# A change to a kernel

A Trainium2 kernel in raw Bass. Each change is traced through the code before it is run; then its result is given, and at the end why.

## The inputs

From the reference program:

~~~python
kernel_name = 'mk_recurrent_d1_jaxref_r8_3ea9d3'
~~~

The reference program's inputs, by name, type and shape:

~~~text
L0_attn_x: float32 [4, 512, 128]
L0_attn_Wq: float32 [8, 128, 128]
L0_attn_Wk: float32 [8, 128, 128]
L0_attn_Wv: float32 [8, 128, 128]
L0_ffn_ln_g: float32 [128]
L0_ffn_ln_b: float32 [128]
L0_ffn_w_qkv: float32 [3072, 128]
L0_ffn_w_lo: float32 [128, 1024]
L0_ffn_rt_q: float32 [2, 128]
L0_ffn_rt_kv: float32 [2, 128]
L0_ffn_qnorm_g: float32 [2, 128]
L0_ffn_cnorm_g: float32 [2, 128]
L0_ffn_null_kv: float32 [2, 2, 16, 1, 64]
L0_ffn_w_q: float32 [2, 1024, 128]
L0_ffn_w_kv: float32 [2, 2048, 128]
L0_ffn_w_out: float32 [2, 128, 1024]
~~~

## The kernel

This version passes the check below. Parts that the changes do not touch are left out, as marked.

~~~python
from contextlib import ExitStack
import numpy as np
import concourse.bass as bass
from concourse import mybir
P = 128
B, N, D = 4, 512, 128
BLK = N // P
NB = B * BLK
HA = 8
DH = 64
H = 16
PAIRS = H // 2
W = 64
NW = N // W
ON_ACT = (3, 4)
WQ = NW - 1
G = 2
NQ, NKV = 32, 128
# ... lines 19 to 22 left out
Q_ROWS = WQ * B * G
Q_AT = 64
NEG = -1.0e30
# ... lines 26 to 28 left out
SCALE = DH**-0.5
UNITS = 4
# ... lines 31 to 39 left out
def shape_constants():
    f = np.float32
    c = {}
    c["ident"] = np.eye(P, dtype=f)
    i = np.arange(P)
    c["causal"] = ((i[:, None] <= i[None, :]) / f(N)).astype(f)
# ... lines 46 to 58 stand in the diff
    for g in range(G):
        for b in range(B):
# ... lines 61 to 63 left out
            for w in range(WQ):
# ... lines 65 to 67 left out
                odd = (w + 1) % 2
# ... lines 69 to 78 left out
def build(nc, dram, out):
    ctx = ExitStack()
    with ctx:
        def sb(name, shape, dt=F32):
            return ctx.enter_context(nc.sbuf_tensor(name, shape, dt))
        def sem(name):
            return ctx.enter_context(nc.semaphore(name))
# ... lines 86 to 89 left out
        sT = sb("sT", [P, B, N])
        loc = sb("loc", [P, B, N])
        ident = sb("ident", [P, P])
# ... lines 93 to 102 stand in the diff
        eps = sb("eps", [P, 2, NITER])
        iota = sb("iota", [P, P])
        own = sb("own", [P, H])
# ... lines 106 to 112 left out
        rtq = sb("rtq", [P, G])
# ... lines 114 to 120 stand in the diff
        RE = sb("RE", [P, CTX])
# ... lines 122 to 130 left out
        qrow_t = sb("qrow_t", [P, Q_ROWS])
# ... lines 132 to 140 stand in the diff
            names = "abcd"[:len(shape)]
            v = region[:, at:at + size]
            if len(shape) == 1:
                return v, at + size
            spec = f"p ({' '.join(names)}) -> p {' '.join(names)}"
            return v.rearrange(spec, **{n: s for n, s in zip(names, shape)}), at + size
# ... lines 147 to 169 stand in the diff
        routed_weights = o
        cq, o = part(stage, o, [G * PAIRS, D])
        ck, o = part(stage, o, [G * PAIRS, D])
# ... lines 173 to 182 left out
        vN, o = part(stage, o, [2, BLK, D])
        simA, o = part(stage, o, [2, 3, N])
        assert o <= before_routed, o
# ... lines 186 to 201 stand in the diff
        assert o <= STAGE, o
# ... lines 203 to 214 stand in the diff
        oT, o = part(stage, o, [B, BLK, G, W])
        OHS, o = part(stage, o, [2, BLK, P])
        oN, o = part(stage, o, [2, BLK, D])
# ... lines 218 to 237 left out
        ps = ctx.enter_context(nc.psum_tensor("ps", [P, 8, N], F32))
# ... lines 239 to 255 left out
        prep_out = sem("prep_out")
        prep_in = sem("prep_in")
        w_out = sem("w_out")
        w_in = sem("w_in")
# ... lines 260 to 271 left out
        pv_done = sem("pv_done")
# ... lines 273 to 275 left out
        roped = sem("roped")
        rot_in = sem("rot_in")
# ... lines 278 to 284 stand in the diff
        pT_out = sem("pT_out")
# ... lines 286 to 296 stand in the diff
        qsel_out = sem("qsel_out")
# ... lines 298 to 332 left out
        def at_least(eng, s, n):
            if not isinstance(n, int) or n > 0:
                eng.wait_ge(s, n)
        def sweep(eng, n, body):
            body(0, True, False)
            with eng.Fori(1, n - 1) as i:
                body(i, False, False)
            body(n - 1, False, True)
# ... lines 341 to 348 left out
        A_STEPS = [[(m, m * P, m * P, (m + 1) * P) for m in range(BLK)],
# ... lines 350 to 357 stand in the diff
            xv = dram["x"].rearrange("b (k p) d -> p (b k) d", p=P)
# ... lines 359 to 362 left out
            sp.dma_start(ident[:], dram["ident"]).then_inc(s_ident, 16)
            sp.dma_start(bv, dram["bv"]).then_inc(s_wb, 16)
            sp.dma_start(bo, dram["bo"]).then_inc(s_wb, 16)
# ... lines 366 to 385 left out
        def _(pool):
# ... lines 387 to 407 left out
            for i, t in enumerate((nkb, nvb)):
                for hf in range(2):
                    rows = slice(hf * DH, (hf + 1) * DH)
                    pool.drain()
                    for g in range(G):
                        flat = t[rows, g].rearrange("p a b -> p (a b)")
                        last = pool.tensor_copy(flat[:, hf::H + 2], nkv[rows, i, g, :])
            last.then_inc(s_null, 1)
            pool.drain()
            pool.memset(zerob[:], 0.0)
            pool.tensor_copy(windowb[:], windowf[:]).then_inc(s_bf, 1)
            pool.wait_ge(prep_in, J_GA + 2)
            def head(h):
                at_least(pool, y_out, 4 * h)
# ... lines 422 to 446 stand in the diff
                for j in range(BLK):
                    for g in range(G):
                        r = g * B + b
# ... lines 450 to 466 stand in the diff
                col = (k + 1 - KV_W0) * G * B + g * B
                pool.tensor_copy(kvcol[:, k % 2, :].unsqueeze(2), kvcode[:, :, bass.ds(b + col, 1)])
                pool.drain()
                for c in range((k + 3) // 2):
                    rows = min(P, W * (k + 2) - c * P)
# ... lines 472 to 478 left out
            def sequence(g, b, it, before):
# ... lines 480 to 482 left out
                src = qsel[:, g, bass.ds(b, 1), NQ:].rearrange("p o (w q) -> p (o w) q", q=NQ)
                for r in range(4):
                    c = pool.tensor_copy(qrep[:, :, r, :], src)
                c.then_inc(rep_in, 1)
# ... lines 487 to 493 stand in the diff
                pool.wait_ge(y_ready, b + 1)
                pool.wait_ge(ft_in, 3 * b + 3)
                pool.tensor_tensor(sN[:, b % 2].rearrange("p j n -> p (j n)"),
                                   sN[:, b % 2].rearrange("p j n -> p (j n)"),
                                   yN[:, b % 2].rearrange("p j n -> p (j n)"), ALU.mult).then_inc(sy_ready, 1)
        @block.tensor
        def _(pe):
            def bank(i, n=1):
                return ps[:, i] if n == 1 else ps[:, i:i + n]
            def job(k):
                at_least(pe, prep_in, k - 3)
                return bank(4 + k % 4)
            def product(to, j, lhs, rhs):
                for k in range(4):
                    h = 8 * (j // 2) + 2 * k + j % 2
                    rows = slice(DH * (h % 2), DH * (h % 2 + 1))
                    t = pe.matmul(to[:, k * D:(k + 1) * D], lhs[rows, h // 2, :], rhs[rows, h // 2, :],
                                  start=True, stop=True)
                return t
            pe.wait_ge(s_wa, 32)
            for j in range(2):
                to = job(J_GA + j)
                for k in range(4):
                    t = pe.matmul(to[:, k * D:(k + 1) * D], aq[:, 4 * j + k, :], ak[:, 4 * j + k, :],
# ... lines 518 to 526 stand in the diff
                for k in range(BLK):
                    t = pe.transpose(to[:, k * P:(k + 1) * P], xn[:, b * BLK + k, :], ident[:])
                t.then_inc(prep_out, 1)
            for b in range(B):
                to = job(J_XLNT + b)
# ... lines 532 to 534 left out
                t.then_inc(prep_out, 1)
            pe.wait_ge(prep_in, J_XNT + B)
# ... lines 537 to 541 left out
            for w in range(WQ):
                for b in range(B):
                    t = pe.matmul(ps[Q_AT:Q_AT + Q_ROWS, 1, 0:W], RTq[:, w * B + b, :],
# ... lines 545 to 558 stand in the diff
            pe.wait_ge(s_bf, 1)
            for b in range(B):
                pe.matmul(bank(b), identb[:], zerob[:], start=True, stop=False)
            def a_y(h, b, jobs=0):
# ... lines 563 to 565 left out
                if jobs:
                    pe.wait_ge(w_in, jobs)
# ... lines 568 to 598 left out
            def weights(job, prior):
# ... lines 600 to 614 left out
                else:
                    t = product(bank(7), job - W_W2C, cv, co)
# ... lines 617 to 630 stand in the diff
            def head(h, first, last):
                for b in range(UNITS):
                    nh, nb = (h, b + 1) if b < UNITS - 1 else (h + 1, 0)
                    more = not (last and b == UNITS - 1)
                    at = 2 * b + (0 if first else W_W2C)
# ... lines 636 to 643 left out
                    if jobs and not more:
# ... lines 645 to 651 stand in the diff
                    if more and jobs:
# ... lines 653 to 670 left out
            for c in range(4):
                n = min(P, CTX - c * P)
                pe.transpose(ps[0:n, 4, c * KV_ROWS:(c + 1) * KV_ROWS], RE[0:KV_ROWS, c * P:c * P + n],
# ... lines 674 to 771 stand in the diff
                    at_least(pe, oh_in, it * 5 + k)
                n = 1 if k == 0 else (k + 3) // 2
                for c in range(n):
                    rows = P if k == 0 else min(P, W * (k + 2) - c * P)
# ... lines 776 to 833 left out
            def project(g, it, part):
# ... lines 835 to 839 left out
                if part == 1:
                    pe.wait_ge(pnT_in, it + 1)
                    pe.matmul(ps[:, 0, 0:WQ * NQ], NV[:, g, :], pnT[:], start=False, stop=True).then_inc(cout_out, 1)
            def sequence(g, b, it, before):
# ... lines 844 to 849 left out
                expand(g, b, it, 1)
# ... lines 851 to 857 stand in the diff
                    mix(pit, 4)
                expand(g, b, it, 3)
# ... lines 860 to 872 stand in the diff
                expand(g, b, it, 7)
# ... lines 874 to 881 stand in the diff
                scores(it, 1)
                turn(it, 2)
# ... lines 884 to 890 stand in the diff
                    null_probs(pit)
# ... lines 892 to 947 left out
        def _(act):
# ... lines 949 to 952 left out
            act.activation(rs3[:, 0, :], tmp3[:, 0, :], ACT.Exp, scale=-0.5).then_inc(s_ln, 1)
            def job(k):
                act.wait_ge(prep_out, k + 1)
                return ps[:, 4 + k % 4, :]
            def evacuate(j0, n, to):
                for j in range(n):
                    act.activation(to[:, 4 * j:4 * j + 4, :], job(j0 + j).rearrange("p (a b) -> p a b", b=D),
                                   ACT.Copy).then_inc(prep_in, 1)
# ... lines 961 to 984 stand in the diff
                if not first:
                    act.wait_ge(r_u, i)
                act.activation(RE[:], rmask[:] if first else RU[:], ACT.Exp, scale=eps[:, 0, bass.ds(i, 1)],
                               accum_out=rsum[:])
                act.drain()
                act.activation(rln[:], rsum[:], ACT.Ln, scale=rinvk[:, 0:1]).then_inc(r_l, 1)
            def a_y(h, b):
                act.wait_ge(y_out, 4 * h + b + 1)
                act.activation(yT[:, b % 2, :], ps[:, 7, :], ACT.Copy).then_inc(y_in, 1)
# ... lines 994 to 1030 left out
                head(h, steps=True)
# ... lines 1032 to 1076 stand in the diff
            def turned(it, k):
                act.wait_ge(xt_out, it * 6 + k + 1)
                act.activation(XT[:, k % 2, :], ps[:, 4, P:2 * P], ACT.Copy).then_inc(xt_in, 1)
            def expanded(g, it, s):
                act.wait_ge(u_out, it * 8 + s + 1)
                act.activation(U[:, :, 2 * s:2 * s + 2, :].rearrange("p w h q -> p h w q"),
                               ps[:, 0, 0:2 * WQ * NQ].rearrange("p (h w q) -> p h w q", h=2, q=NQ),
                               ACT.Copy, scale=cgs[:, g:g + 1]).then_inc(u_act, 1)
# ... lines 1085 to 1100 left out
            def projected(g, b, it):
                act.wait_ge(cout_out, it + 1)
                act.activation(oT[:, bass.ds(b, 1), 0, g, NQ:].rearrange("p o s -> p (o s)"), ps[:, 0, 0:NQ], ACT.Copy)
                act.activation(oT[:, bass.ds(b, 1), 1:, g, :].rearrange("p o j s -> p (o j) s"),
                               ps[:, 0, NQ:WQ * NQ].rearrange("p (j s) -> p j s", s=W),
                               ACT.Copy).then_inc(cout_in, 1)
            def sequence(g, b, it, before):
                if before:
# ... lines 1109 to 1130 stand in the diff
                probs(it, 1)
# ... lines 1132 to 1178 left out
        def _(dve):
# ... lines 1180 to 1302 left out
            exponents()
# ... lines 1304 to 1328 stand in the diff
            dve.drain()
# ... lines 1330 to 1334 left out
            dve.tensor_copy(qcode[:, 0, :], qrow_t[:, 0:gb])
# ... lines 1336 to 1342 stand in the diff
            dve.drain()
# ... lines 1344 to 1395 stand in the diff
                dve.tensor_scalar(U[:, :, 2 * s:2 * s + 2, :].rearrange("p w h q -> p h w q"),
                                  ps[:, 1, 0:2 * WQ * NQ].rearrange("p (h w q) -> p h w q", h=2, q=NQ),
                                  cgs[:, g:g + 1], None, ALU.mult).then_inc(u_dve, 1)
# ... lines 1399 to 1434 left out
            def spread_null(it):
# ... lines 1436 to 1439 left out
                dve.tensor_tensor(pn16[:], pnall[:].unsqueeze(2).broadcast_to([P, WQ * 4, 4]),
                                  own[:, 0:4].unsqueeze(1).broadcast_to([P, WQ * 4, 4]),
                                  ALU.mult).then_inc(pn16_in, 1)
            def null_turned(it):
                dve.wait_ge(pnT_out, it + 1)
                dve.tensor_copy(pnT[:], ps[0:H, 1, 256:256 + WQ * NQ]).then_inc(pnT_in, 1)
            def sequence(g, b, it, before):
                expanded(g, it, 1)
                if before:
# ... lines 1449 to 1464 stand in the diff
# ... lines 1465 to 1512 left out
    rows = lambda w: w.reshape(PAIRS, P, D).transpose(1, 0, 2)
# ... lines 1514 to 1536 left out
~~~

## The check

Each version is built for the chip and then run in the instruction-level simulator with its race detector on. The run must end, and the outputs must be finite and agree with the reference within bounds. A version can fail by a data race, a semaphore race, a deadlock, NaN or inf, wrong values, a read of memory that it has not written, or a refusal by the build. The simulator fills memory that was never written with NaN and refuses most reads of bytes that still belong to an earlier tile.

## Change 1, to the kernel above

~~~diff
--- before.py
+++ after.py
@@ -46,13 +46,16 @@
     inv = (f(1.0) / np.power(f(10000.0), np.arange(0, DH, 2, dtype=f) / f(DH))).astype(f)
     ang = (np.arange(N, dtype=f)[:, None] * inv[None, :]).astype(f)
     cos, sin = np.cos(ang).astype(f), np.sin(ang).astype(f)
-    by_block = lambda t: t.reshape(BLK, P, -1).transpose(1, 0, 2).copy()
-    c["cos"] = by_block(np.concatenate([cos, cos], 1))
-    c["sin"] = by_block(np.concatenate([-sin, sin], 1))
-    q, k = np.arange(P)[:, None] % W, np.arange(P)[None, :]
-    first = np.where(k <= q, 0.0, NEG)
-    later = np.where((k >= q) & (k - W <= q), 0.0, NEG)
-    c["window"] = np.concatenate([first] + [later] * 4, 1).astype(f)
+    by_block = lambda t: t.reshape(BLK, P, -1).transpose(1, 0, 2)
+    both = lambda t: np.stack([by_block(t) * f(SCALE), by_block(t)], 2)
+    c["cos"] = both(np.concatenate([cos, cos], 1))
+    c["sin"] = both(np.concatenate([-sin, sin], 1))
+    q, odd = np.arange(P)[:, None] % W, np.arange(P)[:, None] // W == 1
+    col = np.arange(BLK * P)[None, :]
+    k, i, late = col % W, col // P, col % P // W == 1
+    own = late == odd
+    see = np.where(own, k <= q, k >= q) & ~(~odd & late & (i == 0))
+    c["window"] = np.where(see, 0.0, NEG).astype(f)
     rmask = np.zeros((P, CTX), f)
     rinvk = np.ones((P, 1), f)
     half = np.zeros((P, 3), f)
@@ -93,10 +96,10 @@
         identb = sb("identb", [P, P], BF16)
         causal = sb("causal", [P, P])
         zerob = sb("zerob", [P, N], BF16)
-        cos = sb("cos", [P, BLK, DH])
-        sin = sb("sin", [P, BLK, DH])
-        windowf = sb("windowf", [P, 5 * P])
-        windowb = sb("windowb", [P, 5 * P], BF16)
+        cos = sb("cos", [P, BLK, 2, DH])
+        sin = sb("sin", [P, BLK, 2, DH])
+        windowf = sb("windowf", [P, BLK * P])
+        windowb = sb("windowb", [P, BLK * P], BF16)
         rmask = sb("rmask", [P, CTX])
         rinvk = sb("rinvk", [P, 1])
         half = sb("half", [P, 3])
@@ -114,7 +117,6 @@
         rtk = sb("rtk", [P, G])
         NK = sb("NK", [P, G, H])
         NV = sb("NV", [H, G, D])
-        wscr = sb("wscr", [P, 2, D])
         gscr = sb("gscr", [P, D])
         RS = sb("RS", [P, CTX])
         RU = sb("RU", [P, CTX])
@@ -132,9 +134,9 @@
         qcode = sb("qcode", [P, BLK, G * B])
         rcount = sb("rcount", [P, BLK, G * B])
         rcnt = sb("rcnt", [P, BLK, B])
-        EARLY = 14080
+        EARLY = 14848
         early = sb("early", [P, EARLY])
-        STAGE = 14720
+        STAGE = 13824
         stage = sb("stage", [P, STAGE])
         def part(region, at, shape):
             size = int(np.prod(shape))
@@ -147,23 +149,23 @@
         o = 0
         xnT, o = part(early, o, [B, N])
         xlnT, o = part(early, o, [B, N])
-        xln, o = part(early, o, [B * 7, D])
-        early_of_projections = o
         wqk, o = part(early, o, [PAIRS, 2 * P])
-        W2B, o = part(early, o, [H, D])
+        wv, o = part(early, o, [PAIRS, P])
+        bo, o = part(early, o, [PAIRS, D])
         dead_in_b = o
         GA, o = part(early, o, [HA, D])
         wvT, o = part(early, o, [HA, D])
+        after_b = o
         assert o <= EARLY, o
         o = 0
         xn = sT[:].rearrange("p b (k d) -> p (b k) d", d=D)
         xh2 = loc[:].rearrange("p b (k d) -> p (b k) d", d=D)
         bv, o = part(stage, o, [PAIRS, D])
-        bo, o = part(stage, o, [PAIRS, D])
         aq, o = part(stage, o, [HA, D])
         ak, o = part(stage, o, [HA, D])
         RTk, o = part(stage, o, [B, KV_ROWS])
         RTq, o = part(stage, o, [WQ * B, Q_ROWS])
+        o = 5120
         before_routed = o
         nkb, o = part(stage, o, [G, PAIRS, H])
         nvb, o = part(stage, o, [G, PAIRS, H])
@@ -186,16 +188,17 @@
         end_of_a = o
         o = 0
         pB, o = part(stage, o, [2, NW, P])
-        pTB, o = part(stage, o, [2, NW, P])
-        kT, o = part(stage, o, [N])
-        o = end_of_a
-        qbd, o = part(stage, o, [NW, P])
-        assert o <= routed_weights, o
+        pTB, o = part(stage, o, [NW, P])
+        kT, o = part(stage, o, [2, BLK, W])
+        qT, o = part(stage, o, [N])
+        vS, o = part(stage, o, [2, BLK, P])
+        assert o <= before_routed, o
         o = routed_weights
-        r1, o = part(stage, o, [2, BLK, 4, DH])
-        r2, o = part(stage, o, [2, BLK, 4, DH])
+        r1, o = part(stage, o, [2, 2 * BLK, 2, DH])
+        r2, o = part(stage, o, [2, 2 * BLK, 2, DH])
         rot, o = part(stage, o, [2, BLK, 2 * P])
-        axB, o = part(stage, o, [2, NW, P])
+        axB, o = part(stage, o, [N])
+        vB, o = part(stage, o, [2, BLK, P])
         nmB = sb("nmB", [P, 2, NW])
         rsB = sb("rsB", [P, 2, NW])
         riB = sb("riB", [P, NW])
@@ -203,12 +206,12 @@
         o = 0
         qsel, o = part(early, o, [G, B, 2 * P])
         pC, o = part(early, o, [3, 4, P])
-        axC, o = part(early, o, [H, WQ, NQ])
+        U, o = part(early, o, [WQ, H, NQ])
+        assert o <= dead_in_b - PAIRS * D, o
+        OHQ, o = part(early, dead_in_b, [NB, P])
+        assert o <= after_b, o
+        axC, o = part(early, after_b, [H, WQ, NQ])
         pTC, o = part(early, o, [2, 4 * P])
-        assert o >= early_of_projections, o
-        U, o = part(early, o, [WQ, H, NQ])
-        assert o <= dead_in_b, o
-        OHQ, o = part(early, dead_in_b, [NB, P])
         assert o <= EARLY, o
         o = 0
         ntmp, o = part(stage, o, [WQ, H])
@@ -278,7 +281,11 @@
         qkT_out = sem("qkT_out")
         qT_in = sem("qT_in")
         kT_in = sem("kT_in")
-        sim_out = sem("sim_out")
+        sim_out = [sem("sim_a"), sem("sim_b")]
+        vB_out = sem("vB_out")
+        vB_in = sem("vB_in")
+        vS_zero = sem("vS_zero")
+        vS_in = sem("vS_in")
         max_in = sem("max_in")
         exp_in = sem("exp_in")
         norm_in = sem("norm_in")
@@ -286,11 +293,8 @@
         pT_in = sem("pT_in")
         ax_out = sem("ax_out")
         ax_in = sem("ax_in")
-        w2_loaded = sem("w2_loaded")
         out_out = sem("out_out")
         loc_in = sem("loc_in")
-        loc_zero = sem("loc_zero")
-        qbd_zero = sem("qbd_zero")
         code_out = sem("code_out")
         qcode_in = sem("qcode_in")
         ohq_in = sem("ohq_in")
@@ -350,8 +354,9 @@
                    [(0, 0, P, N), (2, 3 * P, 3 * P, N)],
                    [(1, 0, 2 * P, N)]]
         block = ctx.enter_context(nc.Block())
-        J_GA, J_W2B, J_XNT, J_XLNT, J_XLN, J_END = 0, 2, 6, 10, 14, 21
+        J_GA, J_WV, J_XNT, J_XLNT, J_END = 0, 2, 4, 8, 12
         STEP_HEADS = NITER // UNITS
+        NU = B * PAIRS
         W_NULL, W_W2C = 2 * UNITS, 2 * UNITS + 1
         @block.sync
         def _(sp):
@@ -422,25 +427,25 @@
                 pool.tensor_copy(gscr[:], GA[:, h, :]).then_inc(g_loaded, 1)
             head(0)
             head(1)
-            pool.wait_ge(w_in, W_NULL + 1)
-            pool.memset(qbd, 0.0).then_inc(qbd_zero, 1)
-            pool.wait_ge(prep_in, J_END)
-            pool.memset(loc[:], 0.0).then_inc(loc_zero, 1)
             with pool.Fori(2, HA) as h:
                 head(h)
             pool.wait_ge(w_in, W_W2C + 8)
-            def add(p, b, ahead):
-                u = 4 * p + b + ahead
-                k = (b + ahead) % 2
+            def add(u):
                 pool.wait_ge(roped, u + 1)
-                at_least(pool, qkT_out, u - 1)
-                pool.tensor_tensor(rot[:, k].rearrange("p a b -> p (a b)"),
-                                   r1[:, k].rearrange("p a b c -> p (a b c)"),
-                                   r2[:, k].rearrange("p a b c -> p (a b c)"), ALU.add).then_inc(rot_in, 1)
-            def w2_load(p):
-                if not isinstance(p, int) or p > 0:
-                    pool.wait_ge(out_out, 4 * p)
-                pool.tensor_copy(wscr[:], W2B[:, bass.ts(p, 2), :]).then_inc(w2_loaded, 1)
+                if u >= 2:
+                    pool.wait_ge(qkT_out, u - 1)
+                    pool.wait_ge(norm_in, 2 * (u - 1))
+                pool.tensor_tensor(rot[:, u % 2].rearrange("p a b -> p (a b)"),
+                                   r1[:, u % 2].rearrange("p a b c -> p (a b c)"),
+                                   r2[:, u % 2].rearrange("p a b c -> p (a b c)"), ALU.add).then_inc(rot_in, 1)
+            def shifted(u):
+                pool.wait_ge(vB_in, u + 1)
+                if u >= 2:
+                    pool.wait_ge(ax_out, 2 * (u - 1))
+                pool.tensor_copy(vS[0:W, u % 2], vB[0:W, u % 2])
+                pool.drain()
+                pool.tensor_copy(vS[W:P, u % 2, 1:BLK], vB[W:P, u % 2, 0:BLK - 1]).then_inc(vS_in, 1)
+                pool.drain()
             def pick_columns(b):
                 if b == 0:
                     pool.wait_ge(qcode_in, 1)
@@ -450,17 +455,19 @@
                         t = pool.tensor_scalar(OHQ[:, b * BLK + j, g * W:(g + 1) * W], iota[:, 0:W],
                                                qcode[:, j, r:r + 1], None, ALU.is_equal)
                 t.then_inc(ohq_in, 1)
-            add(0, 0, 0)
-            add(0, 0, 1)
-            def pair(p, first, last):
-                for b in range(UNITS):
-                    if not (last and b >= 2):
-                        add(p, b, 2)
-                    if b == 0:
-                        w2_load(p)
-                    if first:
-                        pick_columns(b)
-            sweep(pool, PAIRS, pair)
+            pool.wait_ge(pv_done, B)
+            pool.memset(vS[W:P, :, 0, :], 0.0).then_inc(vS_zero, 1)
+            pool.drain()
+            add(0)
+            add(1)
+            shifted(0)
+            for u in range(NU):
+                if u + 2 < NU:
+                    add(u + 2)
+                if u < B:
+                    pick_columns(u)
+                if u + 1 < NU:
+                    shifted(u + 1)
             pool.wait_ge(qsel_in, B)
             def onehots(g, b, it, k):
                 at_least(pool, gx_out, it * 6 + k - 1)
@@ -487,7 +494,7 @@
                 for k in range(3, 6):
                     onehots(g, b, it, k)
                     if k == 3 and not before:
-                        pool.wait_ge(loc_in, UNITS * PAIRS)
+                        pool.wait_ge(loc_in, B)
                         pool.memset(oT[:], 0.0).then_inc(oT_zero, 1)
             sequences(pool, sequence)
             for b in range(B):
@@ -518,9 +525,12 @@
                                   start=True, stop=True)
                 t.then_inc(prep_out, 1)
             pe.wait_ge(s_wb, 32)
-            for j in range(4):
-                product(job(J_W2B + j), j, bv, bo).then_inc(prep_out, 1)
             pe.wait_ge(s_ident, 16)
+            for j in range(2):
+                to = job(J_WV + j)
+                for k in range(4):
+                    t = pe.transpose(to[:, k * P:(k + 1) * P], bv[:, 4 * j + k, :], ident[:])
+                t.then_inc(prep_out, 1)
             for b in range(B):
                 to = job(J_XNT + b)
                 pe.wait_ge(s_xn, b + 1)
@@ -545,14 +555,6 @@
                                   xnT[:, b, W * (w + 1):W * (w + 2)],
                                   start=(w == 0 and b == 0), stop=(w == WQ - 1 and b == B - 1))
             t.then_inc(logits, 1)
-            for j in range(7):
-                to = job(J_XLN + j)
-                for k in range(4):
-                    b, w = divmod(4 * j + k, 7)
-                    if k == 0:
-                        pe.wait_ge(prep_in, J_XLNT + 1 + (4 * j + 3) // 7)
-                    t = pe.transpose(to[:, k * P:(k + 1) * P], xlnT[:, b, W * w:W * w + P], ident[:])
-                t.then_inc(prep_out, 1)
             pe.wait_ge(prep_in, J_END)
             pe.wait_ge(r_start, 1)
             pe.wait_ge(s_wv, 16)
@@ -617,14 +619,14 @@
                 t.then_inc(w_out, 1)
             def close(b):
                 pe.matmul(bank(b), identb[:], zerob[:], start=False, stop=True).then_inc(pv_done, 1)
-            def b_project(p, b, ahead):
-                u = 4 * p + b + ahead
-                at_least(pe, roped, u)
-                q, c = (p, b + ahead) if b + ahead < UNITS else (p + 1, b + ahead - UNITS)
+            def b_project(u):
+                b, p = divmod(u, PAIRS)
+                if u > 0:
+                    pe.wait_ge(roped, u)
                 to = ps[:, 0:2].rearrange("p k (a n) -> p (k a) n", a=2)
                 for k in range(BLK):
-                    t = pe.matmul(to[:, k, :], xlnT[:, c, k * P:(k + 1) * P],
-                                  wqk[:, bass.ds(q, 1), :].rearrange("p o n -> p (o n)"), start=True, stop=True)
+                    t = pe.matmul(to[:, k, :], xlnT[:, b, k * P:(k + 1) * P], wqk[:, p, :],
+                                  start=True, stop=True)
                 t.then_inc(qk_out, 1)
             a_y(0, 0)
             a_v(0, 0)
@@ -645,7 +647,7 @@
                         weights(jobs[0], prior=4 * h + b + 1)
                         pe.wait_ge(s_wqk, 16)
                         pe.wait_ge(sT_in, 2)
-                        b_project(0, 0, 0)
+                        b_project(0)
                     if more:
                         a_y(nh, nb, at if jobs and b > 0 else 0 if first else W_NULL + 1)
                     a_scores(h, b, 1)
@@ -674,98 +676,110 @@
                              ident[0:KV_ROWS, 0:KV_ROWS])
             rows = slice(Q_AT, Q_AT + Q_ROWS)
             pe.transpose(ps[:, 5, 0:Q_ROWS], qhalf[rows, :], ident[rows, rows]).then_inc(code_out, 1)
-            def b_turn(p, b, ahead):
-                u = 4 * p + b + ahead
-                k = (b + ahead) % 2
+            def b_turn(u):
                 pe.wait_ge(rot_in, u + 1)
-                at_least(pe, pT_in, u - 1)
+                if u >= 2:
+                    pe.wait_ge(pT_in, u - 1)
                 for i in range(2):
                     for t4 in range(BLK):
-                        t = pe.transpose(ps[:, 2 + i, t4 * P:(t4 + 1) * P], rot[:, k, t4, i * P:(i + 1) * P],
+                        t = pe.transpose(ps[:, 2 + i, t4 * P:(t4 + 1) * P], rot[:, u % 2, t4, i * P:(i + 1) * P],
                                          ident[:])
                 t.then_inc(qkT_out, 1)
-            def b_scores(p, b):
-                u = 4 * p + b
-                pe.wait_ge(qT_in, 2 * u + 2)
+            def b_values(u):
+                b, p = divmod(u, PAIRS)
+                if u >= 1:
+                    pe.wait_ge(vB_in, u)
+                if u >= 2:
+                    pe.wait_ge(ax_in, u - 1)
+                for k in range(BLK):
+                    t = pe.matmul(ps[:, 6, k * P:(k + 1) * P], xlnT[:, b, k * P:(k + 1) * P],
+                                  wv[:, p, :], start=True, stop=True)
+                t.then_inc(vB_out, 1)
+            def b_scores(u):
+                if u > 0:
+                    pe.wait_ge(exp_in, 2 * u)
+                for h in range(2):
+                    pe.matmul(bank(4 + h), identb[:], windowb[:], start=True, stop=True)
+                pe.wait_ge(qT_in, u + 1)
                 pe.wait_ge(kT_in, u + 1)
-                for i in range(2):
-                    at_least(pe, exp_in, 2 * u + i - 1)
-                    for k in range(4):
-                        w = 4 * i + k
-                        at = W * max(w - 1, 0)
-                        pe.matmul(ps[:, 4 + i, k * P:(k + 1) * P], qbd[:, w, :], kT[:, at:at + P],
-                                  start=(k == 0), stop=False)
-                    pe.matmul(bank(4 + i), identb[:], windowb[:, i * P:i * P + N], start=False,
-                              stop=True).then_inc(sim_out, 1)
-            def b_turn_probs(p, b, ahead_turned):
-                u = 4 * p + b
-                for w in range(NW):
-                    if w % 4 == 0:
-                        pe.wait_ge(norm_in, 2 * u + 1 + w // 4)
-                        if ahead_turned and w == 0:
-                            pe.wait_ge(qT_in, 2 * u + 4)
-                        elif ahead_turned:
-                            pe.wait_ge(kT_in, u + 2)
-                    t = pe.transpose(ps[:, 2 + w // 4, (w % 4) * P:(w % 4 + 1) * P], pB[:, b % 2, w, :], ident[:])
+                flat = kT.rearrange("p r i t -> p (r i t)")
+                for i in range(BLK):
+                    for h, odd in ((0, 0), (1, 1), (0, 1), (1, 0)):
+                        rows = slice(DH * h, DH * (h + 1))
+                        w = 2 * i + odd
+                        if odd or i == 0:
+                            keys = kT[rows, :, i, :]
+                        else:
+                            keys = flat[rows, W * i:W * (i + 4)].rearrange("p (c t) -> p c t", t=W)[:, 0:4:3, :]
+                        to = ps[W * odd:W * (odd + 1), 4 + h, i * P:(i + 1) * P]
+                        t = pe.matmul(to.rearrange("p (c t) -> p c t", t=W), qT[rows, W * w:W * (w + 1)], keys,
+                                      start=False, stop=True, skip_group_check=True)
+                        if i == BLK - 1:
+                            t.then_inc(sim_out[h], 1)
+            def b_turn_probs(u):
+                for h in range(2):
+                    pe.wait_ge(norm_in, 2 * u + h + 1)
+                    for i in range(BLK):
+                        t = pe.transpose(ps[:, 2 + h, i * P:(i + 1) * P], pB[:, u % 2, BLK * h + i, :], ident[:])
                 t.then_inc(pT_out, 1)
-            def b_mix(p, b, i):
-                u = 4 * p + b
+            def b_mix(u):
                 pe.wait_ge(pT_in, u + 1)
-                at_least(pe, ax_in, 2 * u + i)
-                for k in range(4):
-                    w = 4 * i + k
-                    t = pe.matmul(ps[:, 6, k * P:(k + 1) * P], xln[:, b * 7 + max(w - 1, 0), :],
-                                  pTB[:, b % 2, w, :], start=True, stop=True)
-                t.then_inc(ax_out, 1)
-            def b_out(p, b, i):
-                u = 4 * p + b
-                if i == 0:
-                    pe.wait_ge(w2_loaded, p + 1)
-                    at_least(pe, loc_in, u)
-                pe.wait_ge(ax_in, 2 * u + i + 1)
-                for hf in range(2):
-                    t = pe.matmul(ps[:, 7, i * N // 2:(i + 1) * N // 2].rearrange("p (w q) -> p w q", q=W),
-                                  wscr[:, hf, :], axB[:, b % 2, 4 * i:4 * i + 4, hf * W:(hf + 1) * W],
-                                  start=(hf == 0), stop=(hf == 1))
-                if i == 1:
+                pe.wait_ge(vS_in, u + 1)
+                pe.wait_ge(vB_in, min(u + 2, NU))
+                for i in range(BLK):
+                    for odd in range(2):
+                        w = 2 * i + odd
+                        for h in range(2):
+                            rows = slice(DH * h, DH * (h + 1))
+                            t = pe.matmul(ps[rows, 6, W * w:W * (w + 1)], (vB if odd else vS)[:, u % 2, i, rows],
+                                          pTB[:, BLK * h + i, W * odd:W * (odd + 1)], start=True, stop=True)
+                            if w == NW - 1:
+                                t.then_inc(ax_out, 1)
+            def b_out(u):
+                b, p = divmod(u, PAIRS)
+                if p == 0 and b > 0:
+                    pe.wait_ge(loc_in, b)
+                pe.wait_ge(ax_in, u + 1)
+                t = pe.matmul(bank(7), bo[:, p, :], axB, start=(p == 0), stop=(p == PAIRS - 1))
+                if p == PAIRS - 1:
                     t.then_inc(out_out, 1)
             def pick_queries(b):
                 pe.wait_ge(ohq_in, b + 1)
                 if b < 2:
-                    pe.wait_ge(roped, UNITS * PAIRS)
+                    pe.wait_ge(roped, NU)
                 else:
                     pe.wait_ge(qsel_in, b - 1)
                 for j in range(BLK):
                     t = pe.matmul(ps[:, b % 2, j * P:(j + 1) * P], xhat[:, b * BLK + j, :],
                                   OHQ[:, b * BLK + j, :], start=True, stop=True)
                 t.then_inc(qsel_out, 1)
-            b_project(0, 0, 1)
+            b_project(1)
+            b_values(0)
             pe.wait_ge(sT_in, B)
-            b_turn(0, 0, 0)
+            b_turn(0)
             pe.wait_ge(qcode_in, 1)
-            def pair(p, first, last):
-                for b in range(UNITS):
-                    before = (p, b - 1) if b > 0 else (None if first else (p - 1, UNITS - 1))
-                    b_scores(p, b)
-                    turned = not (last and b == UNITS - 1)
-                    if not (last and b >= 2):
-                        b_project(p, b, 2)
-                    if before:
-                        b_mix(*before, 0)
-                    if last and b >= 2:
-                        pick_queries(2 * b - 4)
-                        pick_queries(2 * b - 3)
-                    if turned:
-                        b_turn(p, b, 1)
-                    if before:
-                        b_mix(*before, 1)
-                        b_out(*before, 0)
-                        b_out(*before, 1)
-                    if turned:
-                        b_turn_probs(p, b, turned)
-            sweep(pe, PAIRS, pair)
-            end = (PAIRS - 1, UNITS - 1)
-            pe.wait_ge(exp_in, 2 * UNITS * PAIRS)
+            pe.wait_ge(w_in, W_W2C + 8)
+            pe.wait_ge(vS_zero, 1)
+            for u in range(NU):
+                b_scores(u)
+                if u > 0:
+                    b_turn_probs(u - 1)
+                if u + 2 < NU:
+                    b_project(u + 2)
+                else:
+                    at = 2 * (u + 2 - NU)
+                    pick_queries(at)
+                    pick_queries(at + 1)
+                if u > 0:
+                    b_mix(u - 1)
+                if u + 1 < NU:
+                    b_turn(u + 1)
+                if u > 0:
+                    b_out(u - 1)
+                if u + 1 < NU:
+                    b_values(u + 1)
+            end = NU - 1
+            pe.wait_ge(exp_in, 2 * NU)
             def gather(b, it, k):
                 at_least(pe, xt_in, it * 6 + k)
                 if k > 0:
@@ -851,7 +865,7 @@
                 if before:
                     turn_probs(pit, 5)
                 else:
-                    b_turn_probs(*end, False)
+                    b_turn_probs(end)
                 turn(it, 0)
                 expand(g, b, it, 2)
                 if before:
@@ -860,13 +874,11 @@
                 if before:
                     turn_probs(pit, 6)
                 else:
-                    b_mix(*end, 0)
+                    b_mix(end)
                 expand(g, b, it, 4)
                 gather(b, it, 1)
                 if before:
                     mix(pit, 5)
-                else:
-                    b_mix(*end, 1)
                 expand(g, b, it, 5)
                 turn(it, 1)
                 expand(g, b, it, 6)
@@ -874,8 +886,7 @@
                 if before:
                     mix(pit, 6)
                 else:
-                    b_out(*end, 0)
-                    b_out(*end, 1)
+                    b_out(end)
                 gather(b, it, 2)
                 nulls(g, it)
                 scores(it, 0)
@@ -884,7 +895,7 @@
                 if before:
                     project(pg, pit, 0)
                 else:
-                    pe.wait_ge(loc_in, UNITS * PAIRS)
+                    pe.wait_ge(loc_in, B)
                 scores(it, 2)
                 if before:
                     pe.wait_ge(null_in, it + 1)
@@ -961,24 +972,18 @@
             def by_half(to, j):
                 at = 8 * (j // 2) + j % 2
                 return to[:, at:at + 7:2, :]
-            def evacuate_w2b(j0, j1):
-                for j in range(j0, j1):
-                    act.activation(by_half(W2B, j), job(J_W2B + j).rearrange("p (a b) -> p a b", b=D),
-                                   ACT.Copy).then_inc(prep_in, 1)
             evacuate(J_GA, 2, GA)
-            evacuate_w2b(0, 2)
+            evacuate(J_WV, 2, wv)
             act.wait_ge(s_var, 2)
             act.activation(tmp3[:, 1:3, :], var3[:, 1:3, :], ACT.Ln)
             act.drain()
             act.activation(rs3[:, 1:3, :], tmp3[:, 1:3, :], ACT.Exp, scale=-0.5).then_inc(s_ln, 1)
-            evacuate_w2b(2, 4)
             act.wait_ge(s_const, 16 * N_CONST)
             for b in range(B):
                 act.activation(xnT[:, b, :], job(J_XNT + b), ACT.Copy).then_inc(prep_in, 1)
             for b in range(B):
                 act.activation(xlnT[:, b, :], job(J_XLNT + b), ACT.Identity, bias=lnb[:, 0:1],
                                scale=lng[:, 0:1]).then_inc(prep_in, 1)
-            evacuate(J_XLN, 7, xln)
             act.activation(cgs[:], cg[:], ACT.Copy, scale=SCALE)
             act.wait_ge(r_start, 1)
             def descend(i, first=False):
@@ -1032,45 +1037,45 @@
             with act.Fori(STEP_HEADS, HA - 1) as h:
                 head(h)
             head(HA - 1, last=True, jobs=W_W2C)
-            def b_turned(p, b, ahead):
-                u = 4 * p + b + ahead
+            def b_turned(u):
                 act.wait_ge(qkT_out, u + 1)
-                at_least(act, sim_out, 2 * u)
-                q = ps[:, 2, :].rearrange("p (w q) -> p w q", q=W)
-                for hf in range(2):
-                    rows = slice(DH * hf, DH * (hf + 1))
-                    act.activation(qbd[rows, :, W * hf:W * (hf + 1)], q[rows], ACT.Copy,
-                                   scale=SCALE).then_inc(qT_in, 1)
-            def b_exp(p, b, i):
-                u = 4 * p + b
-                act.wait_ge(max_in, 2 * u + i + 1)
-                if i == 0:
-                    at_least(act, pT_out, u - 1)
-                for w in range(4 * i, 4 * i + 4):
-                    t = act.activation(pB[:, b % 2, w, :], ps[:, 4 + w // 4, (w % 4) * P:(w % 4 + 1) * P], ACT.Exp,
-                                       bias=nmB[:, b % 2, w:w + 1], accum_out=rsB[:, b % 2, w:w + 1])
+                act.activation(qT, ps[:, 2, :], ACT.Copy).then_inc(qT_in, 1)
+            def b_exp(u, h):
+                act.wait_ge(max_in, 2 * u + h + 1)
+                if h == 0 and u >= 2:
+                    act.wait_ge(pT_out, u - 1)
+                for i in range(BLK):
+                    at = BLK * h + i
+                    t = act.activation(pB[:, u % 2, at, :], ps[:, 4 + h, i * P:(i + 1) * P], ACT.Exp,
+                                       bias=nmB[:, u % 2, at:at + 1], accum_out=rsB[:, u % 2, at:at + 1])
                 t.then_inc(exp_in, 1)
-            def b_mixed(p, b, i):
-                u = 4 * p + b
-                act.wait_ge(ax_out, 2 * u + i + 1)
-                if i == 0:
-                    at_least(act, out_out, u - 1)
-                act.activation(axB[:, b % 2, 4 * i:4 * i + 4, :],
-                               ps[:, 6, :].rearrange("p (w n) -> p w n", n=P), ACT.Copy).then_inc(ax_in, 1)
-            act.wait_ge(qbd_zero, 1)
-            b_turned(0, 0, 0)
-            def pair(p, first, last):
-                for b in range(UNITS):
-                    before = (p, b - 1) if b > 0 else (None if first else (p - 1, UNITS - 1))
-                    b_exp(p, b, 0)
-                    b_exp(p, b, 1)
-                    if before:
-                        b_mixed(*before, 0)
-                        b_mixed(*before, 1)
-                    if not (last and b == UNITS - 1):
-                        b_turned(p, b, 1)
-            sweep(act, PAIRS, pair)
-            end = (PAIRS - 1, UNITS - 1)
+            def b_probs(u):
+                act.wait_ge(pT_out, u + 1)
+                act.activation(pTB, ps[:, 2:4].rearrange("p k (i n) -> p (k i) n", n=P), ACT.Copy).then_inc(pT_in, 1)
+            def b_mixed(u):
+                act.wait_ge(ax_out, 2 * (u + 1))
+                act.activation(axB, ps[:, 6, :], ACT.Copy).then_inc(ax_in, 1)
+            def b_valued(u):
+                act.wait_ge(vB_out, u + 1)
+                act.activation(vB[:, u % 2], ps[:, 6, :].rearrange("p (k d) -> p k d", d=P), ACT.Copy).then_inc(vB_in, 1)
+            def b_local(b):
+                act.wait_ge(out_out, b + 1)
+                act.activation(loc[:, b, :], ps[:, 7, :], ACT.Copy).then_inc(loc_in, 1)
+            b_valued(0)
+            b_turned(0)
+            for u in range(NU):
+                if u > 0:
+                    b_probs(u - 1)
+                b_exp(u, 0)
+                b_exp(u, 1)
+                if u > 0:
+                    b_mixed(u - 1)
+                if u + 1 < NU:
+                    b_turned(u + 1)
+                    b_valued(u + 1)
+                if u > 0 and u % PAIRS == 0:
+                    b_local(u // PAIRS - 1)
+            end = NU - 1
             def gathered(it, k):
                 act.wait_ge(gx_out, it * 6 + k + 1)
                 act.activation(XN[:, k, :], ps[:, 4, 0:D], ACT.Copy).then_inc(xn_in, 1)
@@ -1109,22 +1114,24 @@
                     mixed(before[2], 3)
                 gathered(it, 0)
                 expanded(g, it, 0)
+                if not before:
+                    b_probs(end)
                 turned(it, 0)
                 expanded(g, it, 2)
                 if before:
                     mixed(before[2], 4)
                 else:
-                    b_mixed(*end, 0)
+                    b_mixed(end)
                 expanded(g, it, 4)
                 gathered(it, 1)
                 if before:
                     mixed(before[2], 5)
-                else:
-                    b_mixed(*end, 1)
                 turned(it, 1)
                 expanded(g, it, 6)
                 if before:
                     mixed(before[2], 6)
+                else:
+                    b_local(B - 1)
                 gathered(it, 2)
                 probs(it, 0)
                 turned(it, 2)
@@ -1304,25 +1311,24 @@
             with dve.Fori(STEP_HEADS, HA - 1) as h:
                 head(h, picks=True)
             head(HA - 1, last=True)
-            def b_rope(p, b, ahead):
-                u = 4 * p + b + ahead
-                k, c = (b + ahead) % 2, (b + ahead) % UNITS
+            def b_rope(u):
+                k = u % 2
                 dve.wait_ge(qk_out, u + 1)
-                at_least(dve, rot_in, u - 1)
-                src = ps[:, 0:2].rearrange("p k (a h e) -> p (k a) h e", a=2, e=DH)
+                if u >= 2:
+                    dve.wait_ge(rot_in, u - 1)
+                src = ps[:, 0:2].rearrange("p k (a h e) -> p (k a) h e", a=4, e=DH)
                 e2 = DH // 2
-                table = lambda t, lo, n: t[:, :, lo:lo + n].unsqueeze(2).broadcast_to([P, BLK, 4, n])
-                dve.tensor_tensor(r1[:, k], src, table(cos, 0, DH), ALU.mult)
-                dve.tensor_tensor(r2[:, k, :, :, 0:e2], src[:, :, :, e2:DH], table(sin, 0, e2), ALU.mult)
-                dve.tensor_tensor(r2[:, k, :, :, e2:DH], src[:, :, :, 0:e2], table(sin, e2, e2),
-                                  ALU.mult).then_inc(roped, 1)
-            def b_kturned(p, b, ahead):
-                u = 4 * p + b + ahead
+                table = lambda t, lo: t[:].rearrange("p k c e -> p (k c) e")[:, :, lo:lo + e2].unsqueeze(2).broadcast_to(
+                    [P, 2 * BLK, 2, e2])
+                dve.tensor_tensor(r1[:, k], src, cos[:].rearrange("p k c e -> p (k c) e").unsqueeze(2).broadcast_to(
+                    [P, 2 * BLK, 2, DH]), ALU.mult)
+                dve.tensor_tensor(r2[:, k, :, :, 0:e2], src[:, :, :, e2:DH], table(sin, 0), ALU.mult)
+                dve.tensor_tensor(r2[:, k, :, :, e2:DH], src[:, :, :, 0:e2], table(sin, e2), ALU.mult).then_inc(roped, 1)
+            def b_kturned(u):
                 dve.wait_ge(qkT_out, u + 1)
-                at_least(dve, sim_out, 2 * u)
-                dve.tensor_copy(kT, ps[:, 3, :]).then_inc(kT_in, 1)
+                dve.tensor_copy(kT, ps[:, 3, :].rearrange("p (i r t) -> p r i t", r=2, t=W)).then_inc(kT_in, 1)
             dve.wait_ge(w_in, W_NULL + 1)
-            b_rope(0, 0, 0)
+            b_rope(0)
             sums(UNITS - 1)
             dve.wait_ge(code_out, 1)
             dve.memset(kvcode[:, 3], 0.0)
@@ -1336,7 +1342,7 @@
             odd_even = qrow_t[:, gb:].rearrange("p (j o r) -> p j o r", o=2, r=gb)
             dve.tensor_tensor(qcode[:, 1:, :], odd_even[:, :, 0, :], odd_even[:, :, 1, :], ALU.add)
             dve.drain()
-            b_kturned(0, 0, 0)
+            b_kturned(0)
             dve.tensor_scalar(rcount[:], qcode[:], 0.5, None, ALU.is_gt).then_inc(qcode_in, 1)
             dve.drain()
             dve.tensor_tensor(rcnt[:], rcount[:, :, 0:B], rcount[:, :, B:], ALU.add)
@@ -1344,52 +1350,36 @@
             dve.tensor_scalar(rcnt[:], rcnt[:], 1.0, None, ALU.add)
             dve.drain()
             dve.reciprocal(rcnt[:], rcnt[:])
-            def b_max(p, b):
-                for i in range(2):
-                    dve.wait_ge(sim_out, 2 * (4 * p + b) + i + 1)
-                    dve.tensor_reduce(nmB[:, b % 2, 4 * i:4 * i + 4], ps[:, 4 + i].rearrange("p (w n) -> p w n", n=P),
+            def b_max(u):
+                for h in range(2):
+                    dve.wait_ge(sim_out[h], 2 * (u + 1))
+                    dve.tensor_reduce(nmB[:, u % 2, BLK * h:BLK * (h + 1)], ps[:, 4 + h].rearrange("p (i n) -> p i n", n=P),
                                       AX.X, ALU.max, negate=True).then_inc(max_in, 1)
-            def b_norm(p, b, i):
-                ws = slice(4 * i, 4 * i + 4)
-                dve.wait_ge(exp_in, 2 * (4 * p + b) + i + 1)
-                dve.reciprocal(riB[:, ws], rsB[:, b % 2, ws])
-                dve.drain()
-                dve.tensor_tensor(pB[:, b % 2, ws], pB[:, b % 2, ws],
-                                  riB[:, ws].unsqueeze(2).broadcast_to([P, 4, P]), ALU.mult).then_inc(norm_in, 1)
-            def b_probs(p, b):
-                u = 4 * p + b
-                dve.wait_ge(pT_out, u + 1)
-                at_least(dve, ax_out, 2 * u - 2)
-                dve.tensor_copy(pTB[:, b % 2], ps[:, 2:4].rearrange("p k (w n) -> p (k w) n", n=P)).then_inc(pT_in, 1)
-            def b_add(p, b):
-                dve.wait_ge(out_out, 4 * p + b + 1)
-                dve.tensor_tensor(loc[:, b, :], loc[:, b, :], ps[:, 7, :], ALU.add).then_inc(loc_in, 1)
+            def b_norm(u, h):
+                at = slice(BLK * h, BLK * (h + 1))
+                dve.wait_ge(exp_in, 2 * u + h + 1)
+                dve.reciprocal(riB[:, at], rsB[:, u % 2, at])
+                dve.drain()
+                dve.tensor_tensor(pB[:, u % 2, at], pB[:, u % 2, at],
+                                  riB[:, at].unsqueeze(2).broadcast_to([P, BLK, P]), ALU.mult).then_inc(norm_in, 1)
             dve.wait_ge(pv_done, B)
-            dve.wait_ge(loc_zero, 1)
             def picked(b):
                 dve.wait_ge(qsel_out, b + 1)
                 dve.tensor_copy(qsel[:, :, b, :].rearrange("p g (j s) -> p g j s", s=W),
                                 ps[:, b % 2, :].rearrange("p (j g s) -> p g j s", g=G, s=W)).then_inc(qsel_in, 1)
-            b_rope(0, 0, 1)
-            def pair(p, first, last):
-                for b in range(UNITS):
-                    before = (p, b - 1) if b > 0 else (None if first else (p - 1, UNITS - 1))
-                    b_max(p, b)
-                    b_norm(p, b, 0)
-                    if not (last and b >= 2):
-                        b_rope(p, b, 2)
-                    else:
-                        picked(2 * b - 4)
-                        picked(2 * b - 3)
-                    if not (last and b == UNITS - 1):
-                        b_kturned(p, b, 1)
-                    b_norm(p, b, 1)
-                    if before:
-                        b_add(*before)
-                    if not (last and b == UNITS - 1):
-                        b_probs(p, b)
-            sweep(dve, PAIRS, pair)
-            end = (PAIRS - 1, UNITS - 1)
+            b_rope(1)
+            for u in range(NU):
+                b_max(u)
+                if u + 2 < NU:
+                    b_rope(u + 2)
+                else:
+                    at = 2 * (u + 2 - NU)
+                    picked(at)
+                    picked(at + 1)
+                if u + 1 < NU:
+                    b_kturned(u + 1)
+                b_norm(u, 0)
+                b_norm(u, 1)
             dve.memset(pC[:, 0], 0.0)
             def expanded(g, it, s):
                 dve.wait_ge(u_out, it * 8 + s + 1)
@@ -1449,16 +1439,12 @@
                     pit = before[2]
                     norms(pit, 6)
                     probs_turned(pit, 5)
-                else:
-                    b_probs(*end)
                 expanded(g, it, 3)
                 if before:
                     probs_turned(pit, 6)
                     spread_null(pit)
                 expanded(g, it, 5)
                 expanded(g, it, 7)
-                if not before:
-                    b_add(*end)
                 null_logits(it)
                 maxima(it, 0)
                 maxima(it, 1)
~~~

### Trace

1. Inventory in diff order.
   - Constants: `cos`/`sin` gain a q/k axis with SCALE folded into q; `window` becomes [128, 512].
   - Layout: `early` 14848, `stage` 13824. `bo` moves to early, `xln`, `W2B`, `wscr` and `qbd` go, and `wv`, `qT`, `vS`, `vB` are new. `pTB`, `axB` and `qT` have one slot.
   - Semaphores: `sim_out` is a pair; `vB_out`, `vB_in`, `vS_zero`, `vS_in` are new; three go.
   - Jobs: 12 instead of 21.
   - Pool: `add(u)`, `shifted(u)`. PE: `b_values`, windowed scores in banks 4/5, `b_mix` in bank 6, `b_out` accumulating in bank 7.
   - ACT takes over the probability and local evacuations. DVE loses them.
   - The phase C handover is changed to match.

2. Space. Early: xnT 0-2048, xlnT to 4096, wqk to 6144, wv to 7168, bo to 8192, GA and wvT to 10240. Phase C: qsel 2048, pC to 3584, U to 7168, which equals `dead_in_b - PAIRS * D`. OHQ is 8192-10240, axC to 13824, pTC to 14848: exact. Stage B: pB 2048, pTB 3072, kT 3584, qT 4096, vS 5120 = `before_routed`. nkb and nvb bring `routed_weights` to 5632. r1, r2, rot, axB, vB take 7680, ending at 13312. Named tensors change by +512 -128 -64 -256 words and the regions by -128, so the total shrinks. Phase A sizes in the omitted lines cannot be added up; yT, vN and simA alone are 1024+1024+3072 = 5120.

3. Prep jobs. PE emits GA 0-1, WV 2-3, XNT 4-7, XLNT 8-11. ACT evacuates in the same order, so `prep_in` ends at 12 = `J_END`. The WV transposes wait `s_wb` 32 and `s_ident` 16. `bv` is [inner, D] per pair, so its transpose gives [D, inner], which `b_values` needs as the moving operand.

4. Are reused bytes dead? r1/r2 lie on cq/ck, and DVE waits `w_in` W_NULL+1. rot lies on cv, and Pool waits W_W2C+8. axB and vB lie on co; ACT writes vB after `vB_out`, from a PE instruction later than every weight product. The Trainium skill (TensorE) says matmuls complete in program order, so the co reads are over. vS lies on simA, and Pool waits `pv_done` B. qT and kT are written after `qkT_out`, again behind the last simA read.

5. Rope. One block holds q 128 | k 128, so `(k a)` with a=4 indexes 2*block + q/k, and `(k c)` in the table matches. Operands are [128, 8, 2, 64] and [128, 8, 2, 32]. Only q is scaled, replacing the removed activation scale.

6. Score indexing. kT flat is r*256 + i*64 + t. Odd windows take `kT[rows, :, i, :]`: windows 2i and 2i+1. Even windows take chunks 0 and 3 from 64i: window 2i at 64i, and 64(i+3) = 256+64(i-1), window 2i-1. At i=3 the slice ends at 448. The i=0 even case reads window 1 as its second chunk, masked by `~(~odd & late & (i == 0))`. The mask's own chunk is k<=q and the previous is k>=q, as before.

7. Does `start=False` add onto the window? The identity matmul has `start=True` over all 128 partitions and 512 columns, so every has_written bit is set. No later score matmul starts a group, so scores add. Could two row tiles hit one bank? The Trainium skill's PSUM page warns of that collision. Among the score matmuls, bank 4 takes only rows 0-63 and bank 5 only rows 64-127, since both bank and rows follow h. No collision between the halves.

8. Mix indexing. Transposed probabilities have partition = key chunk. Odd uses vB block i. Even uses vS: lower half block i, upper half block i-1. At i=0 the upper half is the memset zero, waited for by `vS_zero`. Output rows are 64h, columns 64w; `ax_out` rises by 2 per unit and `b_mixed` waits 2(u+1).

9. Single buffers, middle trip u=10. PE issues scores(10), turn_probs(9), project(12), mix(9), turn(11), out(9), values(11). pTB is rewritten by ACT after `pT_out` 10, behind mix(8). axB is rewritten after `ax_out` 20, behind out(8). qT for 11 follows `qkT_out` 12, behind scores(10). Banks 2/3: turn_probs(9) follows `qT_in` 11 and `kT_in` 11, and turn(11) waits `pT_in` 10. Bank 6: mix(9) waits `vB_in` 11, values(11) waits `ax_in` 10. Banks 4/5: scores wait `exp_in` 20. All are closed.

10. Double buffers. vB[u%2] has two readers, PE mix(u-2) and Pool shifted(u-2). values(u) waits `ax_in` u-1, mix(u-2) waited `vS_in` u-1, and both precede `vB_out` u+1. vS waits `ax_out` 2(u-1). pB waits `pT_out` u-1. rot waits `qkT_out` u-1.

11. Can the new order deadlock? First trip: Pool add(0) needs `pv_done` 4, issued before turn(0). add(1) needs rope(1), whose project(1) precedes turn(0). shifted(0) needs `vB_in` 1, and values(0) has no wait. Middle: add(12) waits `norm_in` 22, the norms of unit 10. DVE kturned(11), ahead of those norms, needs turn(11), hence add(11), which needs only `norm_in` 20. No cycle. Last: picks at u=30 need `roped` 32, and rope(31) ran at DVE trip 29; pick 2 waits `qsel_in` 1. mix(31) waits `vB_in` 32.

12. Bank 7 across sequences. out(8) waits `loc_in` 1; ACT's b_local(0) runs at trip 8 after out(7) gives `out_out` 1. `start` at p=0 resets the bank. loc was xh2, read only in preparation.

13. First phase C sequence. PE turn_probs(31), mix(31), out(31) are met by ACT b_probs, b_mixed, b_local in the same relative order among expand and gather. `loc_in` totals 4, and Pool and PE wait B = 4. U ends below bo, which out(31) still reads. wv under U was last read by values(31), earlier on PE.

14. Remaining doubt. The phase C stage tiles in the omitted lines may meet vS (4608-5120), vB slot 1 or axB, live until out(31). oT waits `loc_in` 4, and ntmp meets only pB slot 0, already transposed. The deciding lines are left out.

15. No fault follows from the printed lines. The riskiest new access is the vB overwrite by ACT with a second reader on Pool; `pe.wait_ge(vS_in, u + 1)` ahead of `ax_in` closes it. The forecast is that the version passes, with an unseen overlay or bound as the residual risk.

Verdict before the run: it passes the check (chance of passing: 80 in 100).

### Result

The version passed the check. It also gave the right result on a Trainium2 chip.

## Why change 1 passed

A near version failed with a data race:

~~~text
RaceCondition: Serialization hazard (Pool instruction with Q7 core 0 writing SBUF partitions 64-79 then Pool instruction with Q7 core 4 writing SBUF partitions 64-79): the earlier instruction is Pool instruction #52 and engine Pool is only synchronized with Pool instructions through #51 when the current instruction issues; two Q7 cores both reading, or both writing, the same 16 SBUF partitions at the same time can corrupt data and hang the Pool engine (seen on trn2 hardware). Make the Pool engine wait for the earlier instruction's completion before it issues the current one.
Earlier instruction:
[cut]
~~~

From that version to this one:

~~~diff
--- before.py
+++ after.py
@@ -444,5 +444,7 @@
                     pool.wait_ge(ax_out, 2 * (u - 1))
                 pool.tensor_copy(vS[0:W, u % 2], vB[0:W, u % 2])
+                pool.drain()
                 pool.tensor_copy(vS[W:P, u % 2, 1:BLK], vB[W:P, u % 2, 0:BLK - 1]).then_inc(vS_in, 1)
+                pool.drain()
             def pick_columns(b):
                 if b == 0:
@@ -456,4 +458,5 @@
             pool.wait_ge(pv_done, B)
             pool.memset(vS[W:P, :, 0, :], 0.0).then_inc(vS_zero, 1)
+            pool.drain()
             add(0)
             add(1)
@@ -697,5 +700,5 @@
                     pe.wait_ge(exp_in, 2 * u)
                 for h in range(2):
-                    pe.matmul(bank(4 + h), identb[:], windowb[:], start=True, stop=False)
+                    pe.matmul(bank(4 + h), identb[:], windowb[:], start=True, stop=True)
                 pe.wait_ge(qT_in, u + 1)
                 pe.wait_ge(kT_in, u + 1)
@@ -711,5 +714,5 @@
                         to = ps[W * odd:W * (odd + 1), 4 + h, i * P:(i + 1) * P]
                         t = pe.matmul(to.rearrange("p (c t) -> p c t", t=W), qT[rows, W * w:W * (w + 1)], keys,
-                                      start=False, stop=(i == BLK - 1), skip_group_check=True)
+                                      start=False, stop=True, skip_group_check=True)
                         if i == BLK - 1:
                             t.then_inc(sim_out[h], 1)
~~~

The most fragile place is Pool's partition starts. `pool.memset(vS[W:P, :, 0, :], 0.0)` starts at partition 64. Cores are counted from the operand's start, so core 0 writes 64-79. The next compute instruction is the `tensor_tensor` of `add(0)`, which spans all 128 partitions, so core 4 writes 64-79. Its wait on `roped` comes from DVE and says nothing about the memset.

The near version lacks the `pool.drain()` between them. Its message names core 0 and then core 4, both writing 64-79, with Pool synchronized only through #51. Memset then `add(0)` is the likely pair, the first met in program order; the message names no lines.

The same direction recurs from the copy into `vS[W:P, u % 2, 1:BLK]` to the next `add` or `pick_columns`, and the drain at the end of `shifted` closes it. The reverse direction, a full-width instruction on core 4 and then that copy on core 0, is closed by the drain between the two copies. The lower copy alone cannot order it.

The rule comes from the message: two Q7 cores may not both read, or both write, the same 16 partitions at once. The Trainium skill (PSUM page) says a drain waits until the engine is fully idle.

The trace in hindsight. The forecast was right, but its reasons missed the most fragile place. Steps 9 to 11 carry it: the single and double buffers and the wait order recount correctly. 

The omission matters. Step 1 lists `add(u)` and `shifted(u)` without the new drains. Steps 8 and 10 follow `vS` only through `vS_zero`, `vS_in` and `ax_out`. No step asks which Q7 core serves partitions 64-79. Step 15 ranks the `vB` overwrite highest, while the near run failed on Pool.

Steps 2, 4 and 14 rest partly on left-out lines: the size of `yT`, where `simA`, `cv` and `co` lie, and the phase C stage tiles. The pass settles those doubts for this run.

To carry over. When a change adds Pool instructions that start at partition 64 beside full-width ones, count the Q7 cores from each operand's start and look for a drain or a completion wait between them in both directions. Waits on other engines' semaphores, such as `roped` here, need not order one Pool instruction behind another.
